# A change to a kernel

A Trainium2 kernel in raw Bass. Each change is traced through the code before it is run; then its result is given, and at the end why.

## The inputs

The reference program's inputs, by name, type and shape:

~~~text
x: float32 [1250, 1024]
src: int32 [20000]
dst: int32 [20000]
L0_gnn_W: float32 [1024, 1024]
L0_gnn_b: float32 [1024]
L0_mix_Wq: float32 [1024, 1024]
L0_mix_bq: float32 [1024]
L0_mix_Wk: float32 [1024, 1024]
L0_mix_bk: float32 [1024]
L0_mix_Wv: float32 [1024, 1024]
L0_mix_bv: float32 [1024]
L0_mix_Wo: float32 [1024, 1024]
L0_mix_bo: float32 [1024]
L0_mix_P: float32 [16, 64, 64]
L0_ffn_Wg: float32 [8, 1024, 128]
L0_ffn_Wu: float32 [8, 1024, 128]
L0_ffn_Wd: float32 [8, 128, 1024]
L0_ffn_Wr: float32 [1024, 8]
L0_ffn_temperature: float32 [1]
~~~

## The kernel

This version passes the check below. Parts that the changes do not touch are left out, as marked.

~~~python
from contextlib import ExitStack
import concourse.bass as bass
import numpy as np
from concourse import mybir
F32 = mybir.dt.float32
F32R = mybir.dt.float32r
F16 = mybir.dt.float16
I32 = mybir.dt.int32
ALU = mybir.AluOpType
ACT = mybir.ActivationFunctionType
AX_X = mybir.AxisListType.X
RMAX = bass.bass_isa.ReduceOp.max
P = 128
N = 1250
D = 1024
NT = (N + P - 1) // P
NP = NT * P
KC = D // P
W = D // 2
BANK = 512
HD = 64
E_EDGES = 20000
NCH = (E_EDGES + 4 * P - 1) // (4 * P) * 4
# ... lines 24 to 40 left out
CHUNKS = ((0, 512), (512, 1024), (1024, 1250))
# ... lines 42 to 58 left out
def _job_ids():
    names = []
    for hf in range(2):
# ... lines 62 to 72 left out
    for hf in range(2):
        for t in range(NT):
            names.append(("h", hf, t))
    return {n: k for k, n in enumerate(names)}
JOB = _job_ids()
JOBS_DVE = {n: k for k, n in enumerate(n for n in JOB if n[0] != "q")}
# ... lines 79 to 83 left out
OH = OW1 + 32768
OS = OH + 40960
OC = OS + 21536
OY = OH + 30720
OP = OY + 20480
TOP = 229368
def gps_layer(nc, x, src, dst, wk_nat, wq_nat, pbd, bk_col, bq_col, wv_pan, bv, wh_pan, bh, wo_t, bo,
              wgu_pan, wd_pan, wr_t, temp, out):
    ctx = ExitStack()
    with ctx:
        def at(name, shape, dt, off):
            return nc.alloc_sbuf_tensor_at(name, shape, dt, offset=off)
        def sem(name):
            return ctx.enter_context(nc.semaphore(name))
        def dram(name, shape, dt=F32):
            return nc.dram_tensor(name, shape, dt, kind="Internal").ap()
        size = {F32: 4, F32R: 4, I32: 4, F16: 2}
        def lay_out(items, start, stop):
            tensors = []
            for name, shape, dt in items:
                tensors.append(at(name, shape, dt, start))
                start += (int(np.prod(shape[1:])) * size[dt] + 31) // 32 * 32
            assert start <= stop, (items[0][0], start - stop)
# ... lines 107 to 113 stand in the diff
        fb_d = dram("fb_d", [1, D])
        wx_d = dram("wx_d", [NEXP, NP])
        deg_d = dram("deg_d", [NP])
        wd_d = dram("wd_d", [5, 2, P, 4, W])
        (ident, wr, wrs, zlog, wexp, dis, vscale, tmp_t, flag, degi, lnw, stats0, bqf) = lay_out((
            ("ident", [P, P], F32), ("wr", [P, KC * NEXP], F32), ("wrs", [P, KC, 2 * NEXP], F32R),
# ... lines 120 to 127 left out
        vst = at("vst", [P, NT, W], F32, OH)
        pbd_s = at("pbd_s", [P, KC, P], F32, OH + 20480)
        foldin = at("foldin", [P, 2, 4, P], F32, OH + 24576)
        kvF0 = at("kvF0", [P, 4, P], F32, OH + 28672)
        srcI, dstI, d5I, d31I, d5F, d31F, srcF, srcG, dmin, cmin, cmax, cin, cx, row4 = lay_out((
# ... lines 133 to 135 left out
            ("cx", [P, 2, 2, NWIN], F32), ("row4", [1, 3, NWIN], F32)), OH + 6 * 2048, OH + 20480)
        xb = at("xb", [P, 3, D], F32, OY)
        xn = at("xn", [P, 2, D], F32, OY + 12288)
        hot1, hot2, cw, ktmp, rest1, rest2 = lay_out((
            ("hot1", [P, RING, P], F16), ("hot2", [P, RING, SRCG], F16), ("cw", [P, 3, SRCG], F32),
            ("ktmp", [P, 2, W], F32), ("rest1", [P, 2, P], F16), ("rest2", [P, 2, SRCG], F16)), OY, OP)
        (iota, iotaW, key1, key2, qmask, rowid, chunk, first2, share, rng, bvb, kbb, bkq, bkf, fbr,
         acc) = lay_out((
            ("iota", [P, SRCG], F16), ("iotaW", [P, NWIN], F32), ("key1", [P, NCHX], F32),
            ("key2", [P, NCHX], F32), ("qmask", [P, 4], F32), ("rowid", [P, NT], F32),
            ("chunk", [P, 2, 2], F32), ("first2", [NWIN, 2], F32), ("share", [1, NWIN], F32),
# ... lines 147 to 153 stand in the diff
        mL = at("mL", [P, 2, W], F32R, OY + 22528)
        woR = [at(f"woR{p}", [P, D], F32, OH + 8192 * p) for p in range(2)]
        woL = [at(f"woL{p}", [P, D], F32R, OH + 8192 * p) for p in range(2)]
        woH = [at(f"woH{p}", [P, D], F32R, OH + 8192 * p + 4096) for p in range(2)]
        kvF1 = at("kvF1", [P, 4, P], F32, OH + 16384)
        dtmp = at("dtmp", [P, 4, NT], F32, OH + 18432)
        drow = at("drow", [4, SRCG], F32, OH + 18432 + 160)
        hH0 = at("hH0", [P, NT, W], F32R, OH)
# ... lines 162 to 170 stand in the diff
        mwL = [at(f"mw{k}L", [P, 4, W], F32R, OW0 + 16384 * k + 8192) for k in range(2)]
        rows4 = at("rows4", [P, 4, W], F32, OS + 12288)
        row5 = at("row5", [P, W], F32, OW1 + 30720)
        bob = at("bob", [P, D], F32, OW0 + 18432)
        coff = [OW0 + 22528, OW1, OW1 + 10240, OW0, OW1 + 20480, OW0 + 10240]
        cR = [at(f"cR{k}", [P, NT, P], F32, off) for k, off in enumerate(coff)]
        cL = [at(f"cL{k}", [P, NT, P], F32R, off) for k, off in enumerate(coff)]
        cH = [at(f"cH{k}", [P, NT, P], F32R, off + 5120) for k, off in enumerate(coff)]
        xz = [[at(f"xz{h}{k}", [P, W], F32, OS + 8192 * h + 2048 * k) for k in range(2)] for h in range(2)]
        x2H0 = at("x2H0", [P, 4, NP], F32R, OH)
        x2L0 = at("x2L0", [P, 4, NP], F32R, OH + 20480)
# ... lines 182 to 190 left out
        sil = at("sil", [P, 2, W], F32, OS + 10240)
        prd = at("prd", [P, 2, W], F32, OS + 14336)
        wB = [at("wB0", [P, W], F32, OS + 18432), at("wB1", [P, W], F32, OS)]
        wdq = [at(f"wdq{k}", [P, 4, W], F32, OW0 + 8192 * k) for k in range(4)]
        wdH = [at(f"wd{q}H", [P, 4, W], F32R, off) for q, off in enumerate(
            (OW0, OW0 + 16384, OH, OH + 16384, OX + 20480, OW1, OW1 + 16384))]
        wdL = [at(f"wd{q}L", [P, 4, W], F32R, off) for q, off in enumerate(
            (OW0 + 8192, OW0 + 24576, OH + 8192, OH + 24576, OX + 28672, OW1 + 8192, OW1 + 24576))]
        hx_off = ((OS, OS + 8192, OS + 4096), (OS + 2048, OS + 6144, OX + 36864))
        hxH = [[at(f"hx{s}{k}H", [P, 4, P], F32R, off) for k, off in enumerate(hx_off[s])] for s in range(2)]
        hxL = [[at(f"hx{s}{k}L", [P, 4, P], F32R, off + 2048) for k, off in enumerate(hx_off[s])] for s in range(2)]
        hs1 = [at(f"hs1_{s}", [P, HALF, 4, P], F32, (OW1, OS + 10240)[s]) for s in range(2)]
# ... lines 203 to 205 left out
        ob_few = at("ob_few", [P, 4, W], F32, OH + 32768)
        ob_many = at("ob_many", [P, 8, W], F32, OW0 + 16384)
        ob_fifth = at("ob_fifth", [P, W], F32, OS)
# ... lines 209 to 227 left out
        O_LOADS = ((0, 1, 0), (1, 2, 1), (2, 3, 2), (3, 4, 3), (4, 5, 12), (5, 10, 4), (10, 13, 9), (13, 14, 1),
                   (14, 15, 2), (15, 16, 3), (16, 17, 0), (17, 20, 4))
        O_LANDING = (0, 1, 2, 3, 5, 4, 5, 1, 2, 3, 0, 4)
        def ob(d):
            first, last, room = next(load for load in O_LOADS if load[0] <= d < load[1])
            room += d - first
            return ob_few[:, room, :] if room < 4 else ob_many[:, room - 4, :] if room < 12 else ob_fifth[:]
        def ob_in(d):
            n = next(n for n, load in enumerate(O_LOADS) if load[0] <= d < load[1])
# ... lines 237 to 245 left out
        def room_in(s, d):
            if s:
                return ob_in(d)
# ... lines 249 to 254 stand in the diff
        ps = nc.alloc_psum_tensor("ps", [P, 8 * BANK], F32)
        def bank(b, n=BANK):
            return ps[:, b * BANK:b * BANK + n]
        def job_bank(name):
            return bank(2 + JOB[name] % 3)
# ... lines 260 to 266 left out
        in_w = [[sem(f"in_w{k}_{piece}") for piece in range(4)] for k in range(2)]
# ... lines 268 to 276 left out
        in_wo = [sem(f"in_wo{k}") for k in range(2)]
        m_st = [sem(f"m_st{k}") for k in range(2)]
        in_bh = sem("in_bh")
        deg_way = sem("deg_way")
        in_q = [sem(f"in_q{k}") for k in range(2)]
# ... lines 282 to 288 stand in the diff
        in_wb = [sem(f"in_wb{k}") for k in range(2)]
        in_gu = [[sem(f"in_gu{k}_{g}") for g in range(2)] for k in range(2)]
        in_d = [sem(f"in_d{k}") for k in range(2)]
        wd_st = [sem(f"wd_st_{part}") for part in ("hi", "lo")]
# ... lines 293 to 329 left out
        m_raw = sem("m_raw")
# ... lines 331 to 334 left out
        h_lo = sem("h_lo")
        c_own = sem("c_own")
# ... lines 337 to 359 left out
        wd_mix = sem("wd_mix")
        wd_hi = sem("wd_hi")
        wd_lo = sem("wd_lo")
# ... lines 363 to 388 left out
        def first_panel(engine, piece):
            cols = slice(piece * 2 * W, (piece + 1) * 2 * W)
            engine.dma_start(wR[0][:].rearrange("q k n -> q (k n)")[:, cols], wv_pan[0][:, cols])\
                .then_inc(in_w[0][piece], 16)
        block = ctx.enter_context(nc.Block())
        @block.sync
        def _(sp):
# ... lines 396 to 407 left out
            def load_panel(k, source):
                for piece in range(4):
                    cols = slice(piece * 2 * W, (piece + 1) * 2 * W)
                    sp.dma_start(wR[k][:].rearrange("q k n -> q (k n)")[:, cols], source[:, cols])\
                        .then_inc(in_w[k][piece], 16)
            def store_window(w):
                t, k = w // 4, w % 4 * WIN
                sp.wait_ge(win_out, w + 1)
                sp.dma_start(c_d[t][k:k + WIN, :].rearrange("j (g c) -> g j c", g=4), cw[:, w % 3, :])\
# ... lines 417 to 444 left out
            load_panel(0, wv_pan[1])
# ... lines 446 to 468 left out
            def load_wo(g):
                if g >= 2:
# ... lines 471 to 484 stand in the diff
                sp.wait_ge(eq, j + 1)
                if c == 2:
                    sp.wait_ge(pads, 2)
                sp.dma_start(qT_d[m, :, first:last], qF[c][:, 0:QW[c]]).then_inc(q_st[c], 16)
# ... lines 489 to 493 left out
            for j in range(24):
# ... lines 495 to 503 left out
                if j == 12:
                    sp.wait_ge(*made(("q", 11)))
                    load_panel(0, wh_pan[0])
                if j >= KC:
                    g, h = (j - KC) // 2, (j - KC) % 2
                    store_m(g, h)
                    if h == 1 and g + 2 < KC:
# ... lines 511 to 522 stand in the diff
                blocks = slice(0 if q == 0 else 4, 4 if q == 0 else 8)
                for part in range(2):
                    source = mt_d[q - 2, part] if 2 <= q < 6 else m_d[q // 6, part, :, blocks, :]
                    sp.dma_start((mwH, mwL)[part][q % 2][:].bitcast(F32), source).then_inc(in_w[0][2 * (q % 2) + part], 16)
            def load_q(t):
                sp.wait_ge(*made(("h", 1, t)))
                cols = slice(t * P, (t + 1) * P)
                for k in range(2):
                    sp.dma_start(qR[k][:, :, cols], qT_d[4 * k:4 * k + 4, :, cols].rearrange("k q n -> q k n"))\
# ... lines 532 to 568 stand in the diff
                sp.dma_start(room(0, d), by4(source)).then_inc(room_in(0, d)[0], 16)
            def load_c(i):
                t, before = i % NT, C_BEFORE[i]
# ... lines 572 to 574 left out
                sp.dma_start(cR[C_ROOM[i]][:], c_d[:, :, t * P:(t + 1) * P].rearrange("c q r -> q c r"))\
# ... lines 576 to 578 left out
            sp.wait_ge(wd_st[0], 256)
            sp.wait_ge(wd_st[1], 256)
            sp.dma_start(rows4[:], x[0:4, :, 0:W].rearrange("t q n -> q t n")).then_inc(in_o[4], 16)
            load_row(4)
            for q in range(2, 7):
                sp.wait_ge(d_mm, HALF * (q - 1))
                load_mix_panel(q)
# ... lines 586 to 589 left out
            sp.wait_ge(own_st, 160)
# ... lines 591 to 629 left out
            def load_wb(n):
# ... lines 631 to 633 left out
                first, last = CHUNKS[c]
                sp.dma_start(wB[n % 2][:, 0:last - first], wx_d[e:e + 1, first:last].to_broadcast([P, last - first]))\
# ... lines 636 to 639 left out
            def store_down(k, part):
                sp.wait_ge((wd_hi, wd_lo)[part], 16 + k + 1)
                sp.dma_start(wd_d[MADE[k] - 2, part], (wdH, wdL)[part][1][:].bitcast(F32)).then_inc(wd_st[part], 16)
# ... lines 643 to 645 left out
            def make_panels(n):
# ... lines 647 to 654 left out
                if n == 8:
                    store_down(1, 1)
                    sp.wait_ge(wd_st[0], 256 + 32)
# ... lines 658 to 666 left out
                if n == 14:
# ... lines 668 to 670 left out
                    sp.wait_ge(wd_st[1], 256 + 80)
# ... lines 672 to 678 left out
            def load_o(n):
                (first, last, room), (hf, t) = O_LOADS[n], down_out(O_LOADS[n][0])
                target = ob(first).unsqueeze(1) if last - first == 1 else ob_many[:, room - 4:room - 4 + last - first, :]
                source = x1_d[t:t + last - first, :, hf * W:(hf + 1) * W].rearrange("t q n -> q t n")
# ... lines 683 to 689 left out
            sp.wait_ge(wd_st[0], 256 + 80)
# ... lines 691 to 715 left out
        @block.gpsimd
        def _(pool):
            pool.memset(ident[:], 0.0).then_inc(ident_ok, 1)
            pool.wait_ge(ident_ok, 1)
            pool.affine_select(out=ident[:], in_=ident[:], compare_op=ALU.not_equal, fill=1.0, base=0,
                               pattern=[[-1, P]], channel_multiplier=1).then_inc(ident_ok, 1)
            split = [0]
            def panel_lo(k, pieces=range(4)):
                for piece in pieces:
                    kcs = slice(2 * piece, 2 * piece + 2)
                    split[0] += 1
                    pool.wait_ge(pan_hi, split[0])
                    pool.tensor_tensor(wL[k][:, kcs, :], wR[k][:, kcs, :], wH[k][:, kcs, :].bitcast(F32),
                                       ALU.subtract).then_inc(pan_lo, 1)
            panel_lo(0)
# ... lines 731 to 752 left out
            pool.tensor_tensor(wrs[:, :, NEXP:2 * NEXP], wr3, wrs[:, :, 0:NEXP].bitcast(F32), ALU.subtract)\
                .then_inc(wrs_ok, 1)
            split[0] += 4
            for w in range(NWIN):
                if w:
                    pool.wait_ge(acc_step, w)
                pool.wait_ge(win_out, w + 1)
                pool.tensor_tensor(acc[:], acc[:], cw[:, w % 3, :], ALU.add).then_inc(acc_step, 1)
            def wo_low(g):
# ... lines 762 to 767 stand in the diff
            pool.wait_ge(acc_step, NWIN)
            for w in range(NWIN - 3, NWIN):
                pool.wait_ge(c_st[w % 3], 16 * (w // 3 + 1))
            pool.memset(qF[2][:, CHUNKS[2][1] - CHUNKS[2][0]:QW[2]], 0.0).then_inc(pads, 1)
            for j in range(24):
# ... lines 773 to 775 left out
                    wo_low((j - KC) // 2 + 1)
                if j == 6:
                    pool.wait_ge(dg_max, 1)
# ... lines 779 to 807 stand in the diff
                pool.wait_ge(u_ok, 2 * HALF * s + (0, HALF, 0)[g] + r + 1)
                earlier = u3(s, r) if g == 1 else u2[s][:, r]
                pool.tensor_tensor(room(s, d), room(s, d), earlier, ALU.add).then_inc(o_sum, 1)
            for d in range(HALF, 2 * NT):
                add_earlier(0, d)
            def add_bias(d):
                pool.wait_ge(d_dr, d + 1)
                pool.tensor_tensor(room(0, d), room(0, d), by4(bob[:, W:D]), ALU.add).then_inc(x_in[1], 1)
            def count_low(i):
                k = C_ROOM[i]
                pool.wait_ge(c_hi, i + 1)
                pool.tensor_tensor(cL[k][:], cR[k][:], cH[k][:].bitcast(F32), ALU.subtract).then_inc(c_lo, 1)
# ... lines 820 to 827 left out
            def gu_low(e):
                p = e % 2
                for g in range(2):
                    pool.wait_ge(gu_hi, 2 * e + g + 1)
                    pool.tensor_tensor(guL[:, p, g], guR[:, p, g], guH[:, p, g].bitcast(F32), ALU.subtract)\
                        .then_inc(gu_lo, 1)
            def mixed_panel(k):
                first, second, target, op = ((0, 1, 1, ALU.subtract), (1, 2, 1, ALU.add), (0, 1, 0, ALU.subtract),
                                             (0, 1, 1, ALU.subtract))[k]
                if k != 2:
                    pool.wait_ge(in_d[0], 16 * (2, 3, 3, 4)[k])
                pool.tensor_tensor(wdq[target][:], wdq[first][:], wdq[second][:], op).then_inc(wd_mix, 1)
            def panel_low(k):
                source, high, low = ((0, 1, 1), (1, 1, 1), (1, 1, 1), (0, 1, 1), (1, 1, 1), (1, 0, 0), (3, 1, 1))[k]
                pool.wait_ge(wd_hi, 16 + k + 1)
                if 1 <= k < 5:
                    pool.wait_ge(wd_st[1], 256 + 16 * k)
                if k:
                    pool.wait_ge(wd_mix, 16 + (0, 1, 2, 3, 4, 4, 4)[k])
                pool.tensor_tensor(wdL[low][:], wdq[source][:], wdH[high][:].bitcast(F32), ALU.subtract).then_inc(wd_lo, 1)
# ... lines 848 to 871 left out
        @block.scalar
        def _(act):
# ... lines 874 to 880 left out
            def ln1_out(t):
# ... lines 882 to 884 left out
                cols = slice(0, D if t else W)
                act.activation(xn[:, t % 2, cols], xb[:, t % 3, cols], ACT.Identity, scale=lnw[:, t % 2, 18:19],
# ... lines 887 to 895 left out
            def fold_high(f, kc):
                name = ("fold", f, kc)
                act.wait_ge(*made(name))
                act.activation(wH[(1, 1, 0, 1)[f]][:, kc, :], job_bank(name), ACT.Copy).then_inc(fold_hi, 1)
# ... lines 900 to 954 left out
            def q_feature(j):
# ... lines 956 to 962 left out
                act.activation(qF[c][:, 0:n], job_bank(name)[:, 0:n], ACT.Relu, scale=1.0 / HD ** 0.5,
                               bias=bqf[:, m:m + 1]).then_inc(eq, 1)
            def wo_high(g):
                act.wait_ge(in_wo[g % 2], 16 * (g // 2 + 1))
                if g >= 2:
                    act.wait_ge(*made(("m", g - 2, 1)))
                act.activation(woH[g % 2][:], woR[g % 2][:], ACT.Copy).then_inc(wo_hi, 1)
            def m_high(g, h):
# ... lines 971 to 977 stand in the diff
                    act.wait_ge(kvf, 2)
                    act.wait_ge(kv_done, 2 * NT)
# ... lines 980 to 982 left out
                    act.activation(kvH[:, 0:4, :], kvF0[:], ACT.Copy).then_inc(kv_hi, 1)
                    act.wait_ge(kvf, 4)
                    act.activation(kvH[:, 4:8, :], kvF1[:], ACT.Copy).then_inc(kv_hi, 1)
# ... lines 986 to 996 left out
                    act.wait_ge(deg_way, 32)
                    act.activation(dtmp[:, 1, :], dtmp[:, 0, :], ACT.Sqrt).then_inc(dg_sqrt, 1)
# ... lines 999 to 1004 stand in the diff
                act.activation(target, source, ACT.Copy, scale=dis[:, t:t + 1]).then_inc(h_hi, 1)
# ... lines 1006 to 1012 stand in the diff
                    act.wait_ge(in_q[q // 4], 32 * HALF)
                elif q == 0:
# ... lines 1015 to 1020 left out
                if s == 0 and i == 0:
                    act.wait_ge(own_st, 160)
                    act.wait_ge(wd_st[0], 256)
                    act.wait_ge(wd_lo, 16)
                if s == 0 and i == 1:
                    act.wait_ge(wd_st[1], 256)
# ... lines 1027 to 1090 left out
            def z_evac(k):
                first, last = ((0, 4), (4, 7), (7, 10))[k]
# ... lines 1093 to 1105 left out
            def gate(n):
                c = n % 3
                cols = CHUNKS[c][1] - CHUNKS[c][0]
# ... lines 1109 to 1111 left out
                act.activation(sil[:, n % 2, 0:cols], bank(PAIR[n % 4][0], cols), ACT.Silu).then_inc(silu_done, 1)
            def panel_high(k):
# ... lines 1114 to 1120 left out
                else:
                    act.wait_ge(wd_mix, 16 + k)
                if k in (1, 3, 4):
                    act.wait_ge(wd_st[0], 256 + 16 * k)
                if k == 6:
                    act.wait_ge(wd_st[0], 256 + 80)
                if k:
                    act.wait_ge(wd_lo, 16 + (k if k < 6 else 5))
                act.activation(wdH[target][:], wdq[source][:], ACT.Copy).then_inc(wd_hi, 1)
# ... lines 1130 to 1153 left out
        def _(dve):
# ... lines 1155 to 1159 left out
            def refine(value, y, t, out_y, step, s):
# ... lines 1161 to 1164 left out
                dve.tensor_scalar(t, t, -0.5, 1.5, ALU.mult, ALU.add).then_inc(step, 1)
# ... lines 1166 to 1168 left out
            def refine_row(value, y, t, out_y, step, s):
                dve.tensor_scalar(t, y, y, value, ALU.mult, ALU.mult).then_inc(step, 1)
                dve.wait_ge(step, s + 1)
                dve.tensor_scalar(t, t, -0.5, 1.5, ALU.mult, ALU.add).then_inc(step, 1)
# ... lines 1173 to 1175 left out
            def ln1_stats(t):
# ... lines 1177 to 1183 left out
                dve.tensor_scalar(st[:, 14:15], st[:, 13:14], EPS, None, ALU.add).then_inc(ln_step, 1)
# ... lines 1185 to 1194 left out
            def x_low(t, halves=range(2)):
                for h in halves:
                    dve.wait_ge(xh_done, 2 * t + h + 1)
                    cols = (slice(None), slice(4 * h, 4 * h + 4), slice(t * P, (t + 1) * P))
                    dve.tensor_tensor(xnL[cols], t1_bank(t, h).rearrange("q (k n) -> q k n", k=4),
                                      xnH[cols].bitcast(F32), ALU.subtract).then_inc(xl_done, 1)
            def v_out(hf, t):
# ... lines 1202 to 1207 left out
                dve.tensor_tensor(vst[:, t, :], job_bank(name), bvb[:], ALU.add).then_inc(ev, 1)
            def k_out(hf, t):
# ... lines 1210 to 1215 left out
                dve.tensor_tensor(ktmp[:, t % 2, :], job_bank(name), kbb[:], ALU.add).then_inc(ev, 1)
# ... lines 1217 to 1303 left out
            def hot_pair(target1, target2, w, column, ready):
                dve.tensor_scalar(target1, iota[:, 0:P], key1[:, column], -512.0 * w, ALU.subtract, ALU.is_equal)
                dve.tensor_scalar(target2, iota[:], key2[:, column], None, ALU.is_equal).then_inc(ready, 1)
            def one_hots(w, begin, end):
                dve.load(span, rng[0:1, w, :])
                first = dve.snap(span[0], min_val=0, max_val=NCH - 1)
                stop = dve.snap(span[1], min_val=2, max_val=NCHX - 1)
                closes = end == SEEN[w + 1]
                def counted(n):
                    if n >= RING:
                        dve.wait_ge(hot_used, n - RING + 1)
                    hot_pair(hot1[:, n % RING, :], hot2[:, n % RING, :], w, bass.ds(first + (n - SEEN[w]), 1), hot_ready)
# ... lines 1316 to 1320 left out
                with dve.Fori(first + SHARE[w], stop) as j:
# ... lines 1322 to 1326 left out
            def kv_out(hf):
# ... lines 1328 to 1331 left out
                for k in range(2):
                    own = slice(k * HD, (k + 1) * HD)
                    dve.tensor_copy(target[own, :, own], bank(5, 4 * HD).rearrange("q (g m) -> q g m", g=4)[own, :, :])\
                       .then_inc(kvf, 1)
            for s in range(NT, 4 * NT):
# ... lines 1337 to 1342 left out
                if NT + 4 <= s < NT + 8:
                    kcs = slice(2 * (t - 4), 2 * (t - 4) + 2)
                    dve.wait_ge(pan_hi, t + 1)
                    dve.tensor_tensor(wL[0][:, kcs, :], wR[0][:, kcs, :], wH[0][:, kcs, :].bitcast(F32), ALU.subtract)\
# ... lines 1347 to 1354 left out
                    fold_low(s // NT - 1, t - 1)
            def m_low(g, h):
# ... lines 1357 to 1364 stand in the diff
            for j in range(24):
                if j < KC:
# ... lines 1367 to 1369 left out
                if j == 0:
                    for hf in range(2):
                        own = slice(4 * hf, 4 * hf + 4)
                        dve.wait_ge(kv_hi, hf + 1)
                        dve.tensor_tensor(kvL[:, own, :], (kvF0, kvF1)[hf][:], kvH[:, own, :].bitcast(F32), ALU.subtract)\
                           .then_inc(kv_lo, 1)
                if j == 1:
                    dve.wait_ge(deg_mm, 1)
                    dve.tensor_scalar(drow[:], bank(6)[0:4, 0:SRCG], 1.0, None, ALU.add).then_inc(dg, 1)
# ... lines 1379 to 1388 left out
            def h_out(hf, t):
# ... lines 1390 to 1392 left out
                    dve.wait_ge(h_hi, k - 1)
                dve.tensor_tensor(htmp[:, t % 2, :], job_bank(name), bhb[:, hf * W:(hf + 1) * W], ALU.add)\
# ... lines 1395 to 1400 stand in the diff
                    cols = slice(t * P, (t + 1) * P)
                    low, high = xnL[:, 0:4, cols], xnH[:, 0:4, cols]
                    source = htmp[:, t % 2, :].rearrange("q (k n) -> q k n", k=4)
                dve.scalar_tensor_tensor(out=low, in0=source, scalar=dis[:, t:t + 1], in1=high.bitcast(F32),
                                         op0=ALU.mult, op1=ALU.subtract).then_inc(h_lo, 1)
            def token_low(s, i):
                dve.wait_ge(hx_hi, 7 * HALF * s + i + 1)
                dve.tensor_tensor(hxL[s][i % 3][:], hx_source(s, i), hxH[s][i % 3][:].bitcast(F32), ALU.subtract)\
                   .then_inc(hx_lo, 1)
            def first_sums(s, r):
                if s == 0:
                    dve.wait_ge(in_q[1], 32 * HALF)
                dve.tensor_tensor(hs1[s][:, r], tokens(s, 0, r + HALF), tokens(s, 1, r + HALF), ALU.add).then_inc(hs, 1)
                dve.wait_ge(hs, 4 * HALF * s + 2 * r + 1)
                dve.tensor_tensor(hs2[s][:, r], hs1[s][:, r], tokens(s, 0, r), ALU.subtract).then_inc(hs, 1)
            def third_sum(s, r):
                dve.tensor_tensor(tokens(s, 0, r + HALF), tokens(s, 0, r), tokens(s, 0, r + HALF), ALU.subtract).then_inc(hs, 1)
            def fourth_sum(s, r):
                dve.tensor_tensor(tokens(s, 1, r), tokens(s, 1, r), hs2[s][:, r], ALU.subtract).then_inc(hs, 1)
            def result(s, d, group):
# ... lines 1421 to 1424 left out
                dve.tensor_tensor(room(s, d), by4(down_bank(group, d % HALF)), room(s, d), ALU.add).then_inc(d_dr, 1)
            def product_out(s, j):
# ... lines 1427 to 1432 left out
                elif q == 2:
                    dve.wait_ge(p1_out, HALF * s + r + 1)
                    dve.tensor_tensor(u2[s][:, r], by4(down_bank(1, r)), u2[s][:, r], ALU.add).then_inc(u_ok, 1)
                elif q == 3:
                    dve.wait_ge(u_ok, 2 * HALF * s + r + 1)
                    dve.tensor_tensor(u3(s, r), by4(down_bank(2, r)), u2[s][:, r], ALU.add).then_inc(u_ok, 1)
# ... lines 1439 to 1451 left out
                        fourth_sum(s, i - 18)
            dve.wait_ge(in_bh, 16)
# ... lines 1454 to 1460 stand in the diff
                        token_low(0, 0)
                        token_low(0, 1)
# ... lines 1463 to 1465 left out
            def add_bias(t):
                dve.wait_ge(in_bo, 16)
                dve.wait_ge(d_dr, t + 1)
                dve.tensor_tensor(x1_rows(0, t), x1_rows(0, t), by4(bob[:, 0:W]), ALU.add).then_inc(x_in[0], 1)
            def add_sums(i):
# ... lines 1471 to 1473 left out
                dve.scalar_tensor_tensor(out=x1_rows(hf, t), in0=by4(bank(5 + i % 2)), scalar=dis[:, t:t + 1],
                                         in1=x1_rows(hf, t), op0=ALU.mult, op1=ALU.add).then_inc(a_dr, 1)
# ... lines 1476 to 1479 left out
            def ln2(t):
# ... lines 1481 to 1484 left out
                dve.tensor_scalar(st[:, 14:15], st[:, 13:14], EPS, None, ALU.add).then_inc(x1s, 1)
# ... lines 1486 to 1492 left out
            def x2_low(t):
                for h in range(2):
# ... lines 1495 to 1497 left out
                    cols = slice(t * P, (t + 1) * P)
                    low = (x2L0[:, :, cols], xnL[:, 4:8, cols])[h]
                    high = (x2H0[:, :, cols], xnH[:, 4:8, cols])[h]
                    dve.tensor_tensor(low, by4(bank(2 * (t % 2) + h)), high.bitcast(F32),
                                      ALU.subtract).then_inc(x2l, 1)
# ... lines 1503 to 1528 left out
            route(dve.tensor_tensor(by_tile(zlog[:]), by_tile(zlog[:]), sums[:, :, 1, :], ALU.add))
# ... lines 1530 to 1532 left out
            route(dve.tensor_scalar(r_inh, r_inh, 1.0, None, ALU.add))
            route(dve.reciprocal(r_inh, r_inh))
            route(dve.tensor_scalar(r_dist, r_inh, CENTER, None, ALU.subtract))
            route(dve.tensor_scalar(r_c, r_inh, -1.0, CENTER, ALU.mult, ALU.add))
# ... lines 1537 to 1573 left out
            def product(n):
                c = n % 3
                cols = CHUNKS[c][1] - CHUNKS[c][0]
# ... lines 1577 to 1584 left out
                first, last = CHUNKS[c]
# ... lines 1586 to 1595 left out
        def _(pe):
# ... lines 1597 to 1613 left out
            def rows(name, t, w, ready=None):
                free_bank(name)
                target, cols = job_bank(name), slice(t * P, (t + 1) * P)
# ... lines 1617 to 1638 left out
            def folded_row():
                pe.wait_ge(bias_ev, 2)
                pe.transpose(bank(5)[0:KC, P:2 * P], bkf[:], ident[:]).then_inc(bias_mm, 1)
# ... lines 1642 to 1661 left out
            def products(t, terms, kcs):
                target, cols = job_bank(("v", 0, t)), slice(t * P, (t + 1) * P)
# ... lines 1664 to 1710 left out
            def window(w, begin, end):
# ... lines 1712 to 1725 left out
                first = pe.snap(span[0], min_val=0, max_val=NCH - 1)
                stop = pe.snap(span[1], min_val=2, max_val=NCHX - 1)
                with pe.Fori(first + SHARE[w], stop):
# ... lines 1729 to 1764 left out
            def columns(name, m, c, w):
                free_bank(name)
                first, last = CHUNKS[c]
                target, block_cols = job_bank(name)[:, 0:last - first], slice(m % 4 * P, (m % 4 + 1) * P)
                for kc in range(KC):
                    pe.matmul(target, wH[w][:, kc, block_cols], xnH[:, kc, first:last], start=(kc == 0), stop=False)
                    pe.matmul(target, wH[w][:, kc, block_cols], xnL[:, kc, first:last], start=False, stop=False)
                    mm = pe.matmul(target, wL[w][:, kc, block_cols], xnH[:, kc, first:last], start=False,
                                   stop=(kc == KC - 1))
                mm.then_inc(mm_done, 1)
            def mixed(g, h):
                name, cols = ("m", g, h), slice(h * W, (h + 1) * W)
                free_bank(name)
# ... lines 1778 to 1786 stand in the diff
                pe.matmul(bank(6)[0:4, 0:SRCG], qmask[:], acc[:], start=True, stop=True).then_inc(deg_mm, 1)
            for j in range(24):
# ... lines 1789 to 1824 left out
            def seven_products(s, q, r):
# ... lines 1826 to 1830 left out
                elif r == 0 and q < 2:
                    pe.wait_ge(wd_lo, 16 + 6 + q)
# ... lines 1833 to 1836 left out
                panel_hi, panel_lo = seven_panel(s, q)
                for k in range(4):
                    hi, lo = hxH[s][i % 3][:, k, :], hxL[s][i % 3][:, k, :]
                    high, low = panel_hi[:, k, :], panel_lo[:, k, :]
# ... lines 1841 to 1876 left out
            def router(k):
                first, last = ((0, 4), (4, 7), (7, 10))[k]
                cols, n = slice(first * P, last * P), (last - first) * P
# ... lines 1880 to 1890 left out
            def logits(k):
                first, last = ((0, 4), (4, 7), (7, 10))[k]
# ... lines 1893 to 1938 left out
            pe.transpose(bank(4)[0:NT * NEXP, 0:P], wexp[:], ident[:]).then_inc(wT_mm, 1)
# ... lines 1940 to 1983 left out
~~~

## The check

Each version is built for the chip and then run in the instruction-level simulator with its race detector on. The run must end, and the outputs must be finite and agree with the reference within bounds. A version can fail by a data race, a semaphore race, a deadlock, NaN or inf, wrong values, a read of memory that it has not written, or a refusal by the build. The simulator fills memory that was never written with NaN and refuses most reads of bytes that still belong to an earlier tile. The race detector takes semaphore waits and drains, with what follows from them, as order. Queue order serves between TensorE's matmuls and transposes, except in the row-tile case below; on another engine it does not order a compute instruction's write after an earlier compute instruction's read, whatever the distance. It also counts as data races, when nothing orders them, two engines on one PSUM bank and 32-partition quadrant, reads included; two matmuls from different row tiles of one tiling mode into one bank and quadrant; and two Pool instructions in which different Q7 cores both read or both write the same 16 partitions, the cores being counted from each operand's start partition. A wait on an engine's compute instruction covers its earlier compute instructions. Most reads of SBUF or PSUM bytes last written under another tensor's name are refused, padding included.

## Change 1, to the kernel above

~~~diff
--- before.py
+++ after.py
@@ -107,7 +107,6 @@
             return tensors
         qT_d = dram("qT_d", [KC, P, NP])
         m_d = dram("m_d", [2, 2, P, KC, W])
-        mr_d = dram("mr_d", [2, P, KC, W])
         mt_d = dram("mt_d", [4, 2, P, 4, W])
         c_d = dram("c_d", [NT, P, NP])
         x1_d = dram("x1_d", [NT, P, D])
@@ -147,7 +146,6 @@
             ("rng", [1, NWIN, 2], I32), ("bvb", [P, W], F32), ("kbb", [P, W], F32), ("bkq", [P, 2, KC], F32),
             ("bkf", [P, KC], F32), ("fbr", [KC, P], F32), ("acc", [P, SRCG], F32)), OP, OC)
         qF = [at(f"qF{c}", [P, QW[c]], F32, OY + 2048 * c) for c in range(3)]
-        mR = at("mR", [P, 2, W], F32, OY + 5120)
         kvH = at("kvH", [P, KC, P], F32R, OY + 10240)
         kvL = at("kvL", [P, KC, P], F32R, OY + 14336)
         mH = at("mH", [P, 2, W], F32R, OY + 18432)
@@ -162,9 +160,10 @@
         hL0 = at("hL0", [P, NT, W], F32R, OH + 20480)
         bhb = at("bhb", [P, D], F32, OS + 16896)
         htmp = at("htmp", [P, 2, W], F32, OS + 4096)
-        mixR = [at(f"mix{k}R", [P, W], F32, OS + 8192 + 2048 * k) for k in range(4)]
-        mixL = [at(f"mix{k}L", [P, W], F32R, OS + 8192 + 2048 * k) for k in range(4)]
-        mixH = at("mixH", [P, W], F32R, OS)
+        mix_off = [[OH + 20480 + 2048 * j for j in range(4)], [OY + 5120, OY + 7168, OH + 16384, OH + 18432]]
+        mixR = [[at(f"mix{p}{j}R", [P, W], F32, off) for j, off in enumerate(mix_off[p])] for p in range(2)]
+        mixL = [[at(f"mix{p}{j}L", [P, W], F32R, off) for j, off in enumerate(mix_off[p])] for p in range(2)]
+        mixH = at("mixH", [P, W], F32R, OH + 28672)
         own = at("own", [P, 4, P], F32, OS + 2048)
         qR = [at(f"qR{k}", [P, 4, NP], F32, (OX, OXL)[k] + 20480) for k in range(2)]
         mwH = [at(f"mw{k}H", [P, 4, W], F32R, OW0 + 16384 * k) for k in range(2)]
@@ -249,6 +248,7 @@
             g, r = divmod(d, HALF)
             return ((in_o[4], 32), (in_o[5], 80), (in_o[4], 112), (in_o[r], 16) if r < 4 else (in_o[5], 96))[g]
         MADE = (6, 3, 2, 5, 4, 0, 1)
+        M_ROWS = (0, 4, 1, 5, 2, 6, 3, 7)
         MIX_MADE = ((1, 3), (3, 5), (0, 2), (2, 4))
         def down_out(d):
             return (0, d) if d < NT else (1, (d - HALF) % NT)
@@ -282,7 +282,6 @@
         in_c = [sem(f"in_c{k}") for k in range(4)]
         in_bo = sem("in_bo")
         in_own = [sem(f"in_own{k}") for k in range(4)]
-        in_mix = [sem(f"in_mix{k}") for k in range(4)]
         own_st = sem("own_st")
         x1_st = [sem(f"x1_st{k}") for k in range(4)]
         wx_st = sem("wx_st")
@@ -471,14 +470,20 @@
                     sp.wait_ge(*made(("m", g - 2, 1)))
                 else:
                     sp.wait_ge(kv_done, 2 * NT)
-                sp.dma_start(woR[g % 2][:], wo_t[g]).then_inc(in_wo[g % 2], 16)
+                sp.dma_start(woR[g % 2][:], wo_t[M_ROWS[g]]).then_inc(in_wo[g % 2], 16)
             def store_m(g, h):
                 k = 2 * g + h
                 sp.wait_ge(*drained(("m", g, h)))
-                sp.dma_start(m_d[h, 0, :, g, :], mH[:, k % 2, :].bitcast(F32)).then_inc(m_st[k % 2], 16)
-                sp.dma_start(m_d[h, 1, :, g, :], mL[:, k % 2, :].bitcast(F32)).then_inc(m_st[k % 2], 16)
-                sp.wait_ge(m_raw, k + 1)
-                sp.dma_start(mr_d[h, :, g, :], mR[:, k % 2, :]).then_inc(m_st[k % 2], 16)
+                sp.dma_start(m_d[h, 0, :, M_ROWS[g], :], mH[:, k % 2, :].bitcast(F32)).then_inc(m_st[k % 2], 16)
+                sp.dma_start(m_d[h, 1, :, M_ROWS[g], :], mL[:, k % 2, :].bitcast(F32)).then_inc(m_st[k % 2], 16)
+            def store_mixed(n):
+                k, (j, q) = n // 4, MIX_MADE[n % 4]
+                sp.wait_ge(wd_hi, n + 1)
+                sp.dma_start(mt_d[q - 2, 0, :, k, :], mixH[:].bitcast(F32)).then_inc(wd_st[0], 16)
+                sp.wait_ge(wd_lo, n + 1)
+                if n:
+                    sp.wait_ge(wd_st[1], 16 * n)
+                sp.dma_start(mt_d[q - 2, 1, :, k, :], mixL[k % 2][j][:].bitcast(F32)).then_inc(wd_st[1], 16)
             def store_q(j):
                 m, c = j // 3, j % 3
                 first, last = CHUNKS[c][0], CHUNKS[c][0] + QW[c]
@@ -511,12 +516,15 @@
                         load_wo(g + 2)
                 if j >= 1:
                     store_q(j - 1)
+                if j >= KC + 4:
+                    store_mixed(j - KC - 4)
             store_q(23)
             sp.wait_ge(*made(("q", 23)))
+            load_panel(1, wh_pan[1])
+            for n in range(12, 16):
+                store_mixed(n)
             for p in range(2):
-                sp.wait_ge(m_st[p], 48 * KC)
-            def load_mix_block(k, j):
-                sp.dma_start(mixR[j][:], mr_d[j % 2, :, k + j // 2 * 4, :]).then_inc(in_mix[j], 16)
+                sp.wait_ge(m_st[p], 32 * KC)
             def load_own(t):
                 sp.dma_start(own[:, t % 4, :], c_d[t, :, t * P:(t + 1) * P]).then_inc(in_own[t % 4], 16)
             def load_mix_panel(q):
@@ -532,37 +540,21 @@
                       .then_inc(in_q[t // HALF], 16)
             for w in range(NWIN - 3, NWIN):
                 sp.wait_ge(c_st[w % 3], 16 * (w // 3 + 1))
-            for j in (3, 1, 0, 2):
-                load_mix_block(0, j)
             for t in range(4):
                 load_own(t)
-            load_panel(1, wh_pan[1])
+            for n in range(NT):
+                sp.wait_ge(c_own, n + 1)
+                sp.dma_start(c_d[n, :, n * P:(n + 1) * P], own[:, n % 4, :]).then_inc(own_st, 16)
+                if n + 4 < NT:
+                    sp.wait_ge(own_st, 16 * (n + 1))
+                    load_own(n + 4)
             for c in range(3):
                 sp.wait_ge(q_st[c], 16 * KC)
-            for n in range(16):
-                k, (j, q) = n // 4, MIX_MADE[n % 4]
-                sp.wait_ge(wd_hi, n + 1)
-                sp.dma_start(mt_d[q - 2, 0, :, k, :], mixH[:].bitcast(F32)).then_inc(wd_st[0], 16)
-                if n % 4 and k < 3:
-                    sp.wait_ge(wd_st[1], 16 * n)
-                    load_mix_block(k + 1, MIX_MADE[n % 4 - 1][0])
-                if 1 <= n <= NT - 4:
-                    sp.wait_ge(own_st, 16 * n)
-                    load_own(n + 3)
-                sp.wait_ge(wd_lo, n + 1)
-                sp.dma_start(mt_d[q - 2, 1, :, k, :], mixL[j][:].bitcast(F32)).then_inc(wd_st[1], 16)
-                if n < NT:
-                    sp.wait_ge(c_own, n + 1)
-                    sp.dma_start(c_d[n, :, n * P:(n + 1) * P], own[:, n % 4, :]).then_inc(own_st, 16)
-                if n % 4 == 3 and k < 3:
-                    sp.wait_ge(wd_st[1], 16 * (n + 1))
-                    load_mix_block(k + 1, j)
             sp.wait_ge(*made(("h", 0, NT - 1)))
-            load_mix_panel(0)
-            for t in range(NT - 1):
+            for q in range(2):
+                load_mix_panel(q)
+            for t in range(NT):
                 load_q(t)
-            load_mix_panel(1)
-            load_q(NT - 1)
             def load_row(d):
                 hf, t = down_out(d)
                 source = x[t][:, hf * W:(hf + 1) * W]
@@ -762,6 +754,26 @@
                 pool.wait_ge(wo_hi, g + 1)
                 pool.tensor_tensor(woL[g % 2][:], woR[g % 2][:], woH[g % 2][:].bitcast(F32), ALU.subtract)\
                     .then_inc(wo_lo, 1)
+            def mixed_sums(k):
+                rooms = mixR[k % 2]
+                pool.wait_ge(m_raw, 4 * k + 4)
+                for n, (first, second, target, op) in enumerate(((3, 1, 1, ALU.subtract), (1, 0, 0, ALU.add),
+                                                                 (3, 0, 3, ALU.subtract), (2, 0, 2, ALU.subtract))):
+                    if n in (1, 2):
+                        pool.wait_ge(wd_mix, 4 * k + n)
+                    pool.tensor_tensor(rooms[target][:], rooms[first][:], rooms[second][:], op).then_inc(wd_mix, 1)
+            def mixed_blocks(n):
+                k, block_of = n // 4, MIX_MADE[n % 4][0]
+                if n % 4 == 0:
+                    mixed_sums(k)
+                pool.wait_ge(wd_mix, 4 * k + 4)
+                if n:
+                    pool.wait_ge(wd_lo, n)
+                    pool.wait_ge(wd_st[0], 16 * n)
+                pool.tensor_copy(mixH[:], mixR[k % 2][block_of][:]).then_inc(wd_hi, 1)
+                pool.wait_ge(wd_hi, n + 1)
+                pool.tensor_tensor(mixL[k % 2][block_of][:], mixR[k % 2][block_of][:], mixH[:].bitcast(F32), ALU.subtract)\
+                    .then_inc(wd_lo, 1)
             pool.wait_ge(kv_done, 2 * NT)
             pool.memset(kvF1[:], 0.0).then_inc(pads, 1)
             pool.wait_ge(hot_used, SEEN[NWIN])
@@ -779,29 +791,14 @@
                     pool.partition_all_reduce(degi[:, 1:2], degi[:, 0:1], P, RMAX).then_inc(dg_max, 1)
                 if j in (15, 17, 19, 21):
                     panel_lo(0, ((j - 15) // 2,))
-            for k in range(4):
-                for n, (first, second, target, op) in enumerate(((3, 1, 1, ALU.subtract), (1, 0, 0, ALU.add),
-                                                                 (3, 0, 3, ALU.subtract), (2, 0, 2, ALU.subtract))):
-                    for j in ((3, 1), (0,), (), (2,))[n]:
-                        pool.wait_ge(in_mix[j], 16 * (k + 1))
-                    if n in (1, 2):
-                        pool.wait_ge(wd_mix, 4 * k + n)
-                    pool.tensor_tensor(mixR[target][:], mixR[first][:], mixR[second][:], op).then_inc(wd_mix, 1)
-                for n in range(4 * k, 4 * k + 4):
-                    room_of = MIX_MADE[n % 4][0]
-                    pool.wait_ge(wd_mix, 4 * k + 4)
-                    if n:
-                        pool.wait_ge(wd_lo, n)
-                        pool.wait_ge(wd_st[0], 16 * n)
-                    pool.tensor_copy(mixH[:], mixR[room_of][:]).then_inc(wd_hi, 1)
-                    pool.wait_ge(wd_hi, n + 1)
-                    pool.tensor_tensor(mixL[room_of][:], mixR[room_of][:], mixH[:].bitcast(F32), ALU.subtract)\
-                        .then_inc(wd_lo, 1)
-                    if n < NT:
-                        pool.wait_ge(in_own[n % 4], 16 * (n // 4 + 1))
-                        pool.tensor_tensor(own[:, n % 4, :], own[:, n % 4, :], ident[:], ALU.add).then_inc(c_own, 1)
-                if k == 0:
-                    panel_lo(1)
+                if j >= KC + 4:
+                    mixed_blocks(j - KC - 4)
+            for n in range(12, 16):
+                mixed_blocks(n)
+            panel_lo(1)
+            for t in range(NT):
+                pool.wait_ge(in_own[t % 4], 16 * (t // 4 + 1))
+                pool.tensor_tensor(own[:, t % 4, :], own[:, t % 4, :], ident[:], ALU.add).then_inc(c_own, 1)
             def add_earlier(s, d):
                 g, r = d // HALF - 1, d % HALF
                 pool.wait_ge(*room_in(s, d))
@@ -971,7 +968,7 @@
                 k, name = 2 * g + h, ("m", g, h)
                 act.wait_ge(*made(name))
                 if k >= 2:
-                    act.wait_ge(m_st[k % 2], 48 * (k // 2))
+                    act.wait_ge(m_st[k % 2], 32 * (k // 2))
                 act.activation(mH[:, k % 2, :], job_bank(name), ACT.Copy).then_inc(m_hi, 1)
             for j in range(24):
                 if j == 0:
@@ -999,6 +996,8 @@
                 if j in (15, 17, 19, 21):
                     panel_hi(0, (j - 15) // 2, 3)
             def h_high(hf, t):
+                if (hf, t) == (0, 8):
+                    act.wait_ge(wd_st[1], 256)
                 act.wait_ge(*drained(("h", hf, t)))
                 target = hH0[:, t, :] if hf == 0 else xnH[:, 0:4, t * P:(t + 1) * P]
                 source = htmp[:, t % 2, :] if hf == 0 else htmp[:, t % 2, :].rearrange("q (k n) -> q k n", k=4)
@@ -1006,7 +1005,7 @@
             for c in range(3):
                 act.wait_ge(q_st[c], 16 * KC)
             for p in range(2):
-                act.wait_ge(m_st[p], 48 * KC)
+                act.wait_ge(m_st[p], 32 * KC)
             def token_high(s, i):
                 q, r = divmod(i, HALF)
                 if q in (0, 1, 4) and s == 0:
@@ -1357,8 +1356,11 @@
                 k, name = 2 * g + h, ("m", g, h)
                 dve.wait_ge(m_hi, k + 1)
                 if k >= 2:
-                    dve.wait_ge(m_st[k % 2], 48 * (k // 2))
-                dve.tensor_copy(mR[:, k % 2, :], job_bank(name)).then_inc(m_raw, 1)
+                    dve.wait_ge(m_st[k % 2], 32 * (k // 2))
+                if k >= 8:
+                    entry = [block for block, _ in MIX_MADE].index(k % 4)
+                    dve.wait_ge(wd_st[1], 16 * (k // 4 * 4 - 8 + entry + 1))
+                dve.tensor_copy(mixR[k // 4 % 2][k % 4][:], job_bank(name)).then_inc(m_raw, 1)
                 dve.tensor_tensor(mL[:, k % 2, :], job_bank(name), mH[:, k % 2, :].bitcast(F32), ALU.subtract)\
                    .then_inc(ev, 1)
             kv_out(1)
@@ -1395,6 +1397,12 @@
                    .then_inc(ev, 1)
             def h_low(hf, t):
                 dve.wait_ge(h_hi, hf * NT + t + 1)
+                if (hf, t) == (0, 0):
+                    dve.wait_ge(wd_st[1], 192)
+                if (hf, t) == (0, 4):
+                    dve.wait_ge(wd_st[0], 256)
+                if (hf, t) == (0, 7):
+                    dve.wait_ge(wd_st[1], 256)
                 if hf == 0:
                     low, high, source = hL0[:, t, :], hH0[:, t, :], htmp[:, t % 2, :]
                 else:
@@ -1454,7 +1462,7 @@
             for c in range(3):
                 dve.wait_ge(q_st[c], 16 * KC)
             for p in range(2):
-                dve.wait_ge(m_st[p], 48 * KC)
+                dve.wait_ge(m_st[p], 32 * KC)
             for hf in range(2):
                 for t in range(NT):
                     if hf and t == NT - 1:
@@ -1778,9 +1786,9 @@
                 if g == 0 and h == 0:
                     pe.wait_ge(kv_lo, 2)
                 pe.wait_ge(wo_lo, g + 1)
-                pe.matmul(job_bank(name), kvH[:, g, :], woH[g % 2][:, cols], start=True, stop=False)
-                pe.matmul(job_bank(name), kvH[:, g, :], woL[g % 2][:, cols], start=False, stop=False)
-                pe.matmul(job_bank(name), kvL[:, g, :], woH[g % 2][:, cols], start=False, stop=True)\
+                pe.matmul(job_bank(name), kvH[:, M_ROWS[g], :], woH[g % 2][:, cols], start=True, stop=False)
+                pe.matmul(job_bank(name), kvH[:, M_ROWS[g], :], woL[g % 2][:, cols], start=False, stop=False)
+                pe.matmul(job_bank(name), kvL[:, M_ROWS[g], :], woH[g % 2][:, cols], start=False, stop=True)\
                   .then_inc(mm_done, 1)
             def degrees():
                 pe.wait_ge(acc_step, NWIN)
~~~

### Trace

1. The hunks, in order.
- `mr_d` goes.
- `mR` (OY+5120, 4096 bytes) goes.
- `mixR`/`mixL` become two sets of four 2048-byte rooms. Set 0 is OH+20480..28672. Set 1 is OY+5120, OY+7168, OH+16384, OH+18432. `mixH` moves to OH+28672.
- `M_ROWS` is new and `in_mix` goes.
- SP: `load_wo` and `store_m` use `M_ROWS`, the third store is dropped, `store_mixed` is new. The `own` loop, `load_panel(1)` and `load_mix_panel(1)` move.
- Pool: `mixed_sums`/`mixed_blocks` run from j=12, `panel_lo(1)` and the `own` adds follow.
- ACT and DVE: `m_st` counts go from 48 to 32. New waits in `h_high`, `h_low`, `m_low`. The DVE copy now goes into `mixR`.
- PE: `kvH`/`kvL` rows go through `M_ROWS`.

2. Row mapping. Job k=2g+h writes `mixR[k // 4 % 2][k % 4]`. For g=0,1 the rows are 0 and 4, for g=2,3 they are 1 and 5, for g=6,7 they are 3 and 7. Thus group K=k//4 holds rows K and K+4, with room index 2*(g%2)+h. The removed load read `mr_d[j % 2, :, k + j // 2 * 4, :]`: half j%2, row K+4*(j//2). This is identical. `wo_t[M_ROWS[g]]`, `kvH[:, M_ROWS[g], :]` and the `m_d` store all use the same row. Row 4 is needed at g=1, earlier than before. PE waits `kv_lo` 2 at g=0, h=0, which covers both halves of `kvH` and `kvL`. The mapping closes.

3. `m_st` counts. Each job now issues two DMAs, 32 per job. Job k waits 32*(k//2): k=2 waits 32, k=15 waits 224 on parity 1 for jobs 1,3,...,13, which is seven jobs. Final 32*KC=256 is eight jobs. Each is the full sum of everything issued on that semaphore so far, so the Trainium skill's warning about partial DMA counts does not bite.

4. Room reuse on DVE. For k>=8 the wait is 16*(k//4*4-8+entry+1), the blocks order being 1,3,0,2. k=8 (room 0, entry 2) waits 48, the store n=2. k=9 waits 16, n=0. k=10 (room 2, entry 3) waits 64, n=3. k=11 waits 32, n=1. k=12 waits 112, n=6. k=15 waits 96, n=5. Can 48 be reached with n=2 still in flight? `store_mixed` waits `wd_st[1]` at 16*n before issuing low store n, so these DMAs are serial and 48 means n=0..2 landed. The store waits `wd_lo` n+1, so Pool's accesses of that room came first. The four sums that read across rooms all precede block 0 through `wd_mix` 4k+4. Closed.

5. Pool dataflow. `mixed_sums(k)` waits `m_raw` 4k+4, the copy into room 3 and, as a wait covers earlier instructions, the other three. Sums: r1=r3-r1; after wd_mix 4k+1, r0=r1+r0; after 4k+2, r3=r3-r0; r2=r2-r0. Every read after write has its wait, and the write of r3 follows the completed first read. `mixH` for n waits `wd_lo` n (last reader on Pool) and `wd_st[0]` 16*n (high store n-1). High store n is issued only after `wd_hi` n+1, so it is serial too. The low part is written in place and stored under `mixL`, the name that wrote it.

6. Deadlock during the j loop. Pool at j=12 needs `m_raw` 4, made at DVE j=11. SP at j=12 does store_m, load_wo and store_q before `store_mixed(0)`, which needs Pool's j=12. DVE k=8 at j=16 needs store n=2, SP j=14, Pool j=14. k=12 at j=20 needs n=6, SP j=18. Pool j=15 waits `pan_hi` from ACT j=15. ACT's m_high k=7 needs the store of k=5, SP j=13. The panel itself is loaded at SP j=12, ahead of that j's `store_mixed`. `woR` for g is loaded at SP j=2g+5 ahead of `store_mixed`, while Pool splits it at about j=2g+6. Each dependence points to an earlier j or an earlier place in the same j. Group 3 needs `m_raw` 16 at DVE j=23, and blocks 12..15 run after the loop on both SP and Pool. No cycle.

7. Bytes under the rooms before first write. Set 0 covers `pbd_s` and `foldin`, OH+20480..28672. DVE's first copy follows `m_hi` 1, hence `made` of an m job, hence every earlier PE instruction. Printed lines show no other late user of them. `mixH` covers `kvF0`, read by ACT into `kvH` and by DVE into `kvL`. Pool's write follows `m_raw` 4, after both. Room [1][2] covers `kvF1` exactly, written at k=6, after `kv_lo` 2 through PE. Room [1][3], OH+18432, covers `dtmp` and `drow`, written at k=7, j=15. Is the degree work over by then? ACT's Sqrt waits `deg_way` 32, which ends the DMA of `drow`, and `dg_max` is used at j==6. The DVE refinement lines are left out, so the exact j cannot be shown. Nothing printed puts it after 15. Rooms [1][0],[1][1] end at OY+9216, below `kvH` at OY+10240. `qF[2]` starts at OY+4096. Its 1024 bytes, if QW[2] is 256 as NP=1280 implies, end at OY+5120.

8. Bytes under the rooms afterwards. `hL0` tile t starts at OH+20480+2048*t. Tiles 0..3 are set 0, last read by low stores n=8..11, closed by `wd_st[1]` 192 at (0,0). Tile 4 is `mixH`, closed by `wd_st[0]` 256. Tile 7 spans OH+34816..36864 and room [1][0] starts at OH+35840, closed by `wd_st[1]` 256 at (0,7), which covers tiles 8 and 9 too. Tiles 5 and 6 are under `qF`, with the q_st waits kept. `hH0` tiles 8 and 9 are OH+16384..20480, ACT's `wd_st[1]` 256 at (0,8). Every overlap has its wait, and stores 12..15 are issued before anything on SP that waits for h.

9. The moved tail. `load_panel(1, wh_pan[1])` still follows `made(("q", 23))`. Pool's `split` counter still goes pieces of panel 0, then panel 1. `own`: loads 0..3, then store n after `c_own` n+1, load n+4 after own_st 16*(n+1). For n=5 that is 96, the sum of all six issued, and the load is t=9. Stores 6..9 may overlap, but later waits use 160. Pool waits in_own 16*(t//4+1), and load t+4 is issued only after `c_own` t+1. SP stalls in this loop until `panel_lo(1)` is done. That needs ACT's split of panel 1, whose load is already issued; its place on ACT is left out. No printed ACT wait before it needs a later SP DMA: `h_high` at (0,8) needs only stores already issued.

10. `load_mix_panel(1)` now precedes every load_q. Its target is OW0+16384..32768 and it follows `made(("h", 0, NT - 1))`. Panel 0 was last read by h half 0, while half 1 uses panel 1. `bob` and `cR` in those bytes come later. Semaphores in_w[0][2] and [3] had their earlier increments consumed before h began. `load_q(9)` still waits made(h,1,9) and follows the q_st waits. The source `m_d` is complete by the m_st waits.

11. Removed names. `mr_d`, `mR`, `in_mix` and `load_mix_block` have no printed use left. `wd_hi`, `wd_lo` and `wd_mix` still end at 16, and both `wd_st` at 256, which the later 16+ and 256+ waits expect.

12. No fault was found. The riskiest new access is DVE's copy into a reused room at k=8..15, closed by the `wd_st[1]` wait together with the serial issue in `store_mixed`. What remains open is the room over `dtmp`, whose readers are partly left out. The forecast is a pass.

Verdict before the run: it passes the check (chance of passing: 82 in 100).

### Result

The version failed with a data race.

~~~text
RaceCondition: Single-core race (core 0)
WRITE(hL0_129) without proper synchronization with prior op READ(mixH_148) which is Pool instruction #141, but this WRITE is only synchronized with Pool instructions through #140.
Prior Instruction I-1359 :  PL TensorTensor wait:S[wd_hi]>=16 out=[dt.float32r@mix12L_146_set:[[512, 128], [1, 512]]] in=[dt.float32@mix12R_138_set:[[512, 128], [1, 512]], dt.float32@mixH_148_set:[[512, 128], [1, 512]]] op=AluOpType.subtract  update:S[wd_lo]++1
Current Instruction I-6407 : DVE TensorScalarPtr wait:S[wd_st_hi]>=256 out=[dt.float32r@hL0_129_set+2048:[[5120, 128], [1, 512]]] in=[dt.float32@htmp_131_set:[[1024, 128], [1, 512]], dt.float32@dis_54_set+4:[[10, 128], [1, 1]], dt.float32@hH0_128_set+2048:[[5120, 128], [1, 512]]] op0=AluOpType.mult reverse0=False op1=AluOpType.subtract reverse1=False apply_transpose=False is_tensor_scalar_addr=False is_scalar_tensor_tensor=True is_tensor_tensor_scan=False negate_second_output=False  update:S[h_lo]++1
~~~

## Trying a fix

The message pairs DVE's write of `hL0` with Pool #141, a subtract that waits `wd_hi` 16 and reads `mixH`: block n=15. Offset 2048 floats is 8192 bytes, so the write is `hL0` tile 4 at OH+28672, where the change puts `mixH`. The added wait at (0, 4), `wd_st[0]` 256, counts high stores. `store_mixed(15)` issues its high store after `wd_hi` 16, which Pool's copy #140 raises; the subtract for `mixL` follows that copy and may still be reading. Step 8 took the store for the last reader. The repair must order both readers: keep the store wait and add `wd_lo` 16. At (0, 0), (0, 7) and (0, 8) the waits count low stores, each issued after its `wd_lo`, so they need nothing.

~~~diff
--- before.py
+++ after.py
@@ -1402,4 +1402,5 @@
                 if (hf, t) == (0, 4):
                     dve.wait_ge(wd_st[0], 256)
+                    dve.wait_ge(wd_lo, 16)
                 if (hf, t) == (0, 7):
                     dve.wait_ge(wd_st[1], 256)
~~~

With `wd_lo` 16 DVE follows Pool's last subtract, and `wd_st[0]` 256 still covers the store's read. No cycle arises: that subtract needs only Pool's own copy and waits already passed. Increments of `wd_lo` past 16 come from `panel_low`, later on Pool, so they are ordered after the sixteen counted. A second fault may be hidden in left-out lines, for instance a later user of the moved rooms, but the printed overlaps hold. Chance of passing: 85 in 100.

The patched version passed the check.

The run confirms the cause and the cure; the patched version was not run on a chip. The added wait orders a reader that nothing ordered, adds no excess, and gives up only an unsafe overlap. One claim is too narrow: "add `wd_lo` 16" is not the sole choice, since moving `wd_st[1]` 256 from (0, 7) to (0, 4) would also cover that reader. No other printed place needs mending.

## Why change 1 failed

The deciding rule comes from the message and the stated check: a wait covers an instruction and its predecessors, not a later reader. The chip is exposed too: the Trainium skill's architecture overview calls unsynchronised access by two engines a real hazard, and an early DVE write would corrupt the last `mixL` block. Before the change `mixH` stood at OS, where `hL0` ends, so the bytes were disjoint.

The trace in hindsight. Step 8 went wrong at "Tile 4 is `mixH`, closed by `wd_st[0]` 256."

Step 5 already had the evidence. Pool's refill of `mixH` waits for `wd_lo` n and also for `wd_st[0]` 16*n, one wait for each reader. DVE's overwrite needed the same kind of pair and had only the second.

Step 8's closing claim "Every overlap has its wait" falls with it, and step 12 named the `mixR` reuse as the riskiest access when the tile over `mixH` was riskier. The waits for tiles 0 to 3 and for tiles 7 to 9 are recounted and hold. Step 6 also has a harmless slip: at j=12 SP makes no `load_wo` call, since h is 0 there and the call needs h == 1; its conclusion stands, and the patched version ran to the end.

To carry over. When a buffer is moved under one that another engine later overwrites, list every last reader of the old bytes and match each to a wait. A wait on a store's semaphore covers the store and what the store waited for, not a compute read that the same producer merely released; it covers that read only where the store waited for it too, as each low store here does.
